# A change to a kernel

A Trainium2 kernel in raw Bass. Each change is traced through the code before it is run; then its result is given, and at the end why.

## The inputs

From the reference program:

~~~python
kernel_name = 'mk_conv_attn_hybrid_d2_conv_nchw512_r2_44bffa'
~~~

The reference program's inputs, by name, type and shape:

~~~text
x: float32 [4, 256, 32, 32]
L0_conv_wq: float32 [32, 256]
L0_conv_wk: float32 [32, 256]
L0_conv_wv: float32 [256, 256]
L0_conv_gamma: float32 [1]
L1_attn_gn_scale: float32 [256]
L1_attn_gn_bias: float32 [256]
L1_attn_w_qkv: float32 [256, 768]
L1_attn_b_qkv: float32 [768]
L1_attn_w_proj: float32 [256, 256]
L1_attn_b_proj: float32 [256]
L1_ffn_Wr: float32 [256, 8]
L1_ffn_br: float32 [8]
L1_ffn_W1: float32 [8, 256, 1024]
L1_ffn_b1: float32 [8, 1024]
L1_ffn_W2: float32 [8, 1024, 256]
L1_ffn_b2: float32 [8, 256]
~~~

## The kernel

This version passes the check below. Parts that the changes do not touch are left out, as marked.

~~~python
from contextlib import ExitStack
import numpy as np
import concourse.bass as bass
from concourse import mybir
F32 = mybir.dt.float32
F32R = mybir.dt.float32r
I32 = mybir.dt.int32
ALU = mybir.AluOpType
ACT = mybir.ActivationFunctionType
AX = mybir.AxisListType
P = 128
B, C, N = 4, 256, 1024
CT = C // P
NB = N // P
HALF = 512
D = 32
# ... lines 17 to 19 left out
E, H = 8, 1024
KC = H // P
TB = B * NB
TILES = TB + E - 1
# ... lines 24 to 35 left out
    def __init__(self, eng, sem, base=0):
        self.eng, self.sem, self.base, self.n = eng, sem, base, 0
# ... lines 38 to 42 left out
def raw(ap):
    return ap.bitcast(F32)
def flat(bank_pair):
    return bank_pair.rearrange("p a n -> p (a n)")
# ... lines 47 to 58 left out
class Phase:
    def __init__(self, nc, ctx, tag):
        self.nc, self.ctx, self.tag = nc, ctx, tag
    def sb(self, name, shape, dt=F32):
        return self.ctx.enter_context(self.nc.sbuf_tensor(self.tag + name, shape, dt))
    def ps(self, name, shape):
        return self.ctx.enter_context(self.nc.psum_tensor(self.tag + name, shape, F32))
# ... lines 66 to 70 left out
def layer_norm(nc, st, done, lnt, res, mv, var, rstd, tmp, blocks=range(NB)):
    some = slice(blocks[0], blocks[-1] + 1)
# ... lines 73 to 76 left out
        last = nc.vector.tensor_scalar(lnt[:, j, :], res[:, j, :], mv[:, j, 0:1], rstd[:, j:j + 1],
                                       ALU.subtract, ALU.mult)
    last.then_inc(done, 1)
def moments(nc, st, mv, bst, pause, blocks=range(NB), done=None):
    st.wait()
    nc.vector.memset(pause[:, :], 0.0)
    for j in blocks:
        aggregate = nc.vector.bn_aggr(mv[:, j, :], bst[:, j, :])
        if done is not None and j == NB - 1:
            aggregate.then_inc(done, 1)
# ... lines 87 to 90 left out
        last = nc.tensor.transpose(dst[:, j // 4, j % 4 * P:(j % 4 + 1) * P], blocks(j), ident[:, :])
# ... lines 92 to 103 left out
class Heads:
# ... lines 105 to 110 left out
        self.mrow = [self.sb(f"mrow_{x}", [NB, P], F32R) for x in ("hi", "lo")]
# ... lines 112 to 116 left out
    def sb(self, name, shape, dt=F32):
        return self.memory.enter_context(self.nc.sbuf_tensor("s_" + name, shape, dt, side="right"))
# ... lines 119 to 124 left out
    def load(self, sp, io, t, j):
# ... lines 126 to 128 left out
        for st, parts in zip(self.stk[s], ((q_hi, q_lo, q_hi), (k_hi, k_hi, k_lo))):
            for r, part in enumerate(parts):
                sp.dma_start(raw(st[r * D:(r + 1) * D, :]), part).then_inc(self.stack_in[s], 16)
        sp.dma_start(self.vh[s][:, :, :],
                     io["v_scr"][:, bass.ds(h, 1)].rearrange("p o (j d) -> p (o j) d", d=D)).then_inc(self.stack_in[s], 16)
    def maxima(self, pe, ps_m, g, s, nb, first=False):
        n_st, m_st = self.stk[s]
        for half in range(2):
# ... lines 137 to 141 left out
        for half in range(2):
# ... lines 143 to 145 left out
    def least(self, dve, t, j, first=False):
# ... lines 147 to 151 left out
    def max_turn(self, pe, dst, ident, t, j):
        pe.wait_ge(self.v_mh, SLOTS * t + j + 1)
        self.nc.tensor.transpose(dst[0:NB, 0:P], self.nmaxes[:, :], ident[:, :]).then_inc(self.pe_maxt, 1)
    def row_hi(self, act, src, t, j, first=False):
# ... lines 156 to 159 left out
    def row_lo(self, dve, src, t, j):
        dve.wait_ge(self.a_mrow, SLOTS * t + j + 1)
        self.nc.vector.tensor_tensor(self.mrow[1][:, :], src[0:NB, 0:P], raw(self.mrow[0][:, :]), ALU.subtract).then_inc(self.v_mrow, 1)
    def max_rows(self, sp, t, j):
        sp.wait_ge(self.v_mrow, SLOTS * t + j + 1)
        for part in range(2):
            sp.dma_start(raw(self.stk[j % SLOTS][0][STACK + part:STACK + part + 1, :]),
                         raw(self.mrow[part][:, :])).then_inc(self.maxrow_in[j % SLOTS], 16)
def conv_phase(nc, io, keep, hd):
    with ExitStack() as ctx:
        ph = Phase(nc, ctx, "a_")
        sb, ps, sem = ph.sb, ph.ps, ph.sems
        ident, gmat = keep["ident"], sb("gmat", [P, P])
        w_qk0, w_v0 = sb("w_qk0", [P, CT, 2 * D]), sb("w_v0", [P, CT, C])
        w_qk1, w_v1 = sb("w_qk1", [P, CT, 4, P]), sb("w_v1", [P, CT, C])
        w_qk1s = [sb(f"w_qk1_{x}", [P, CT, 4, P], F32R) for x in ("hi", "lo")]
        w_v1s = [sb(f"w_v1_{x}", [P, CT, C], F32R) for x in ("hi", "lo")]
        b_qk1, gnw = sb("b_qk1", [P, 4]), sb("gnw", [P, CT, 2])
        b_v1, b_pr, gamma = sb("b_v1", [P, C]), sb("b_pr", [P, C]), sb("gamma", [P, 1])
        x_c, x_t = sb("x_c", [P, CT, N]), [sb(f"x_t{k}", [P, NB, C]) for k in range(2)]
        res, lnt = [sb(f"res{k}", [P, NB, C]) for k in range(2)], sb("lnt", [P, NB, C])
# ... lines 181 to 185 left out
        expd = sb("expd", [P, NB, N])
        hi0, lo0 = sb("conv_hi", [2 * D, N], F32R), sb("conv_lo", [2 * D, N], F32R)
        hi = [sb(f"head_hi{s}", [P, N], F32R) for s in range(2)]
        lo = [sb(f"head_lo{s}", [P, N], F32R) for s in range(2)]
# ... lines 190 to 198 left out
        ps_e = [ps(f"ps_e{k}", [P, 2, HALF]) for k in range(2)]
# ... lines 200 to 205 left out
        spilled, v_stored = [sem(f"spilled{s}") for s in range(2)], hd.v_stored
# ... lines 207 to 212 left out
        v_lo, v_v1, v_sums, g_res = sem("v_lo", "v_v1", "v_sums", "g_res")
# ... lines 214 to 217 left out
        w2_hi = sb("w2_hi", [P, PIECE], F32R)
        w2_in, w2_lo_out = [sem(f"w2_in{k}") for k in range(2)], [sem(f"w2_lo_out{k}") for k in range(2)]
        w2_hi_out, g_whi, g_wlo = sem("w2_hi_out", "g_whi", "g_wlo")
# ... lines 221 to 227 stand in the diff
            (w_v1[:, :, :], io["w_v1"].rearrange("(t p) m -> p t m", p=P)),
            (b_qk1[:, :], io["b_qk1"]), (gnw[:, :, :], io["gnw"]),
            (b_v1[:, :], io["b_v1"].partition_broadcast(P)),
# ... lines 231 to 234 left out
        with nc.Block(no_gpsimd_drain=True) as block:
            @block.sync
            def _(sp):
                def image_in(b):
                    sp.dma_start(x_c[:, :, :], io["x_c"][b].rearrange("(t p) n -> p t n", p=P)).then_inc(xc_in, 16)
                def stacks(b):
# ... lines 241 to 245 left out
                    for st, parts in ((n_st, (k_hi, k_lo, k_hi)), (m_st, (q_hi, q_hi, q_lo))):
                        for r, part in enumerate(parts):
                            sp.dma_start(raw(st[r * D:(r + 1) * D, :]), raw(part)).then_inc(stack_in, 16)
                def max_rows(b):
                    sp.wait_ge(a_mrow, b + 1)
                    for part in range(2):
                        sp.dma_start(raw(stk[b % 2][0][STACK + part:STACK + part + 1, :]),
                                     raw(mrow[part * NB:(part + 1) * NB, :])).then_inc(maxrow_in, 16)
# ... lines 254 to 257 left out
                def heads_out(b):
                    for it in range(4):
                        g, k = it // 2, it % 2
# ... lines 261 to 269 stand in the diff
                    sp.dma_start(io["v_scr"][:, b * NH:(b + 1) * NH].rearrange("p h x -> p (h x)"),
                                 vhead[:, :, :, :].rearrange("p h j d -> p (h j d)")).then_inc(v_stored, 16)
                sp.dma_start(w_qk0[:, :, :], io["w_qk0"].rearrange("(t p) m -> p t m", p=P)).then_inc(qk0_in, 16)
                for half, arrived in enumerate((xc_half_in, xc_in)):
# ... lines 274 to 283 left out
                for b in range(B):
                    if b == 2:
                        for s in range(2):
                            sp.wait_ge(spilled[s], 64)
# ... lines 288 to 300 left out
                for s in range(2):
                    sp.wait_ge(spilled[s], 64 * B)
            @block.gpsimd
            def _(pool):
# ... lines 305 to 312 left out
                def w2_split(n):
# ... lines 314 to 320 left out
                    nc.gpsimd.tensor_tensor(w2_raw[:, k, :].bitcast(F32R), w2_raw[:, k, :], raw(w2_hi[:, :]), ALU.subtract).then_inc(g_wlo, 1)
                    pool.dma_start(io["w2_scr"][0, e][:, cols], raw(w2_hi[:, :])).then_inc(w2_hi_out, 16)
# ... lines 323 to 334 left out
                for b in range(B):
# ... lines 336 to 340 left out
                    for n, (normed, count, rows) in enumerate(parts):
                        pool.wait_ge(normed, count)
                        nc.gpsimd.tensor_tensor(r[:, rows, :], r[:, rows, :], lnt[:, rows, :], ALU.add).then_inc(g_res, 1)
# ... lines 344 to 346 left out
                    nc.gpsimd.tensor_tensor(r[:, :, :], r[:, :, :], over_blocks(b_pr[:, :], NB), ALU.add).then_inc(g_res, 1)
# ... lines 348 to 356 left out
            def _(act):
                def project(b):
# ... lines 359 to 361 left out
                    nc.scalar.activation(hi0[:, :], flat(ps_m[0:2 * D]), ACT.Copy).then_inc(a_hi0, 1)
# ... lines 363 to 373 left out
                def exponentials(b, after):
                    for m in range(NB):
# ... lines 376 to 378 left out
                        nc.scalar.activation(expd[:, m, :], flat(ps_e[m % 2]), ACT.Exp).then_inc(a_exp, 1)
                        if after and 1 <= m <= PIECES:
                            values_piece(b + 1, m - 1)
                def heads_in(b):
# ... lines 383 to 388 left out
                    for t in range(CT):
                        for h, done in ((h_hi, a_hhi), (h_c, a_h)):
                            nc.scalar.activation(h[:, t, :], flat(ps_e[t]), ACT.Identity,
# ... lines 392 to 400 stand in the diff
                    values_piece(0, n)
                act.wait_ge(consts_in, all_consts)
                nc.scalar.activation(w_qk1s[0][:, :, :, :].rearrange("p t g m -> p (t g m)"),
# ... lines 404 to 406 left out
                for b in range(-1, B):
                    if b >= 1:
                        heads_in(b - 1)
                    if b + 1 < B:
# ... lines 411 to 413 left out
                        exponentials(b + 1, after=(b + 2 < B))
                heads_in(B - 1)
            @block.tensor
            def _(pe):
# ... lines 418 to 454 left out
                def max_turn(b):
# ... lines 456 to 460 left out
                    nc.tensor.transpose(turned_max, raw(msplit[:, :]), ident[:, :]).then_inc(pe_maxt, 1)
# ... lines 462 to 487 left out
                def norms(b, part):
                    if part == 0:
                        pe.wait_ge(v_ln, b + 1)
                        for t in range(CT):
                            turn(nc, ps_e[t], lambda j: lnt[:, j, t * P:(t + 1) * P], ident).then_inc(pe_lnt, 1)
                    else:
                        if b + 2 < B:
                            pe.wait_ge(v_max, 2 * (NB * (b + 2) + part))
                        else:
                            pe.wait_ge(hd.v_max, 2 * (part if b < B - 1 else NB))
                        pe.wait_ge(*((v_gst, 2 * b + 2), (v_gdev, b + 1))[part - 1])
                        nc.tensor.matmul(sums, gmat[:, :], (mvc[:, :, 0], gw[:, :])[part - 1], start=True, stop=True).then_inc(pe_gn, 1)
                        pe.wait_ge(v_sums, 2 * b + part)
                def heads_qk(b, it):
                    pe.wait_ge(a_hhi, 2 * b + 2)
                    if it < CT:
                        pe.wait_ge(a_h, 2 * b + it + 1)
                    if b == 0 and it == 0:
                        pe.wait_ge(v_wlo, 2)
                    if it >= 2:
                        pe.wait_ge(v_lo, 4 * b + it - 1)
                    products = ((0, h_hi), (1, h_hi), (0, h_lo))
                    for i, (w, h) in enumerate(products):
                        if i == 2 and it == 0:
                            pe.wait_ge(v_hlo, 2 * b + 2)
                        for half in range(2):
                            for t in range(CT):
                                last = nc.tensor.matmul(ps_e[it % 2][:, half, :], w_qk1s[w][:, t, it, :],
# ... lines 516 to 518 left out
                def heads_v(b, q):
                    pe.wait_ge(v_lo, 4 * b + 3 + q)
                    for j in range(4):
                        toks = slice((4 * q + j) * P, (4 * q + j + 1) * P)
                        products = [(h[:, t, toks], w_v1s[w][:, t, :]) for h, w in ((h_hi, 0), (h_hi, 1), (h_lo, 0)) for t in range(CT)]
                        for i, (h, w) in enumerate(products):
                            last = nc.tensor.matmul(ps_e[q][:, j // 2, j % 2 * C:(j % 2 + 1) * C], h, w,
                                                    start=(i == 0), stop=(i == len(products) - 1))
                    last.then_inc(pe_v1, 1)
                def turn_half(half):
                    pe.wait_ge(*((v_lnh, 1), (v_ln, B))[half])
                    if half == 0:
# ... lines 531 to 537 stand in the diff
                        if g % NB == 0:
                            pe.wait_ge(*hd.loaded(hd.stack_in, 16 * STACK_DMAS, 0, g // NB))
                        if g == 0:
# ... lines 541 to 554 left out
                for b in range(-1, B):
                    for j in range(NB if b >= 0 else 0):
                        outputs(b, j)
                        if b:
                            for part, n in precedes.get(j, ()):
                                part(b - 1, n)
# ... lines 561 to 584 left out
                done = NB
# ... lines 586 to 598 left out
            def _(dve):
# ... lines 600 to 606 left out
                def project(b):
                    dve.wait_ge(a_hi0, b + 1)
                    nc.vector.tensor_tensor(lo0[:, :], flat(ps_m[0:2 * D]), raw(hi0[:, :]), ALU.subtract).then_inc(v_lo0, 1)
# ... lines 610 to 614 left out
                def split_max(b):
# ... lines 616 to 623 left out
                    nc.vector.tensor_tensor(msplit[:, NB:2 * NB], nmaxes[:, :], raw(msplit[:, 0:NB]), ALU.subtract).then_inc(v_split, 1)
                def residual(b, j):
# ... lines 626 to 634 left out
                    nc.vector.scalar_tensor_tensor(res[b % 2][:, j, :], ps_v[:, j % 2, 0:C], rg[:, :], x_t[b % 2][:, j, :],
                                                   ALU.mult, ALU.add).then_inc(v_res0, 1)
                    dve.wait_ge(v_res0, NB * b + j + 1)
                    st.did(nc.vector.bn_stats(bst[:, j, :], res[b % 2][:, j, :]))
                def norm_half(half):
                    b, blocks = B - 1, HALVES[half]
                    moments(nc, st, mv, bst, pause, blocks)
                    st.wait()
                    if half == 0:
                        dve.wait_ge(g_res, 2 * b - 1)
                    layer_norm(nc, st, (v_lnh, v_ln)[half], lnt, res[b % 2], mv, var, rstd, tmp, blocks)
# ... lines 646 to 651 left out
                def norms(b, part):
# ... lines 653 to 668 left out
                    elif part == 1:
# ... lines 670 to 672 left out
                        nc.vector.tensor_tensor(gdev[:, :], mvc[:, :, 0], mg[:, :], ALU.subtract).then_inc(v_gd1, 1)
# ... lines 674 to 676 left out
                        nc.vector.tensor_tensor(gw[:, :], gdev[:, :], mvc[:, :, 1], ALU.add).then_inc(v_gdev, 1)
                    else:
                        dve.wait_ge(pe_gn, 2 * b + 2)
                        nc.vector.tensor_scalar(var[:, 0:CT], sums, GN_EPS, None, ALU.add).then_inc(v_sums, 1)
# ... lines 681 to 686 left out
                        nc.vector.tensor_tensor(gab[:, 1, :], gnw[:, :, 1], tmp[:, 0:CT], ALU.subtract).then_inc(v_gab, 1)
                def split_weights():
                    for n, (w, s) in enumerate(((w_qk1, w_qk1s), (w_v1, w_v1s))):
                        flat_w = lambda x: x[:, :, :, :].rearrange("p t g m -> p (t g m)") if n == 0 else x[:, :, :].rearrange("p t m -> p (t m)")
                        dve.wait_ge(a_whi, n + 1)
                        nc.vector.tensor_tensor(flat_w(s[1]), flat_w(w), raw(flat_w(s[0])), ALU.subtract).then_inc(v_wlo, 1)
                def split_h(b):
                    for t in range(CT):
                        dve.wait_ge(a_hhi, 2 * b + t + 1)
                        dve.wait_ge(a_h, 2 * b + t + 1)
                        if b:
                            dve.wait_ge(pe_v1, 2 * b)
# ... lines 699 to 706 stand in the diff
                        dve.wait_ge(v_stored, 16 * b)
                    nc.vector.tensor_tensor(vhead[:, :, 4 * q:4 * q + 4, :].rearrange("p h j d -> p j h d"),
                                            flat(ps_e[q]).rearrange("p (j h d) -> p j h d", h=NH, d=D),
                                            b_v1[:, :].rearrange("p (o h d) -> p o h d", o=1, d=D).to_broadcast([P, 4, NH, D]),
                                            ALU.add).then_inc(v_v1, 1)
# ... lines 712 to 726 left out
                for b in range(B):
                    for j in range(NB):
                        if b:
                            for part, n in precedes.get(j, ()):
                                part(b - 1, n)
                        if b + 1 < B and not (b and j == NB - 1):
                            block_max(b + 1, j)
                            if j == NB - 1:
                                split_max(b + 1)
# ... lines 736 to 749 stand in the diff
                        project(b + 2)
                norm_half(1)
                hd.row_lo(dve, ps_v[:, 0, :], 0, 0)
                done = NB
                for n in range(3):
                    norms(B - 1, n)
                    more = TAIL_BLOCKS.get(("norms", n), 0)
                    head_blocks(done, more)
                    done += more
                split_h(B - 1)
                for n in range(4):
                    heads_qk(B - 1, n)
                    more = TAIL_BLOCKS.get(("qk", n), 0)
                    head_blocks(done, more)
                    done += more
                for n in range(2):
                    heads_v(B - 1, n)
def head_phase(nc, io, keep, sems, hd):
    with ExitStack() as ctx:
        ph = Phase(nc, ctx, "h_")
        sb, ps, sem = ph.sb, ph.ps, ph.sems
        HEADS = B * NH
        ident, ones = keep["ident"], sb("ones", [P, D])
        hd.slots(range(EARLY, SLOTS))
        stk, vh = hd.stk, hd.vh
        expd = sb("expd", [P, NB, N])
# ... lines 776 to 780 left out
        ps_m, ps_e = keep["ps_v0"], [keep["ps_v1"], ps("ps_e1", [P, 2, HALF])]
# ... lines 782 to 801 left out
        with nc.Block(no_gpsimd_drain=True) as block:
            @block.sync
            def _(sp):
                sp.dma_start(ones[:, :], io["allones"][:, 0:D]).then_inc(ones_in, 16)
                def head(t, j, first=False, left=SLOTS):
# ... lines 807 to 809 left out
                    if not first:
# ... lines 811 to 814 left out
                        if j == 2:
                            sp.dma_start(raw(keep["w2_hi"][:, bass.ds(t, 1)]).rearrange("p o k m -> p (o k m)"),
                                         io["w2_scr"][0, bass.ds(t, 1)].rearrange("o p m -> (o p) m")).then_inc(sems["w_in"], 16)
                            sp.dma_start(keep["w2_rest"][:, bass.ds(t, 1)].rearrange("p o k m -> p (o k m)"),
                                         io["w2"][bass.ds(t, 1)][:, :, SPLIT * C:KC * C].rearrange("o p m -> (o p) m")).then_inc(sems["w_in"], 16)
# ... lines 820 to 831 left out
            def _(pool):
                for s in range(EARLY, SLOTS):
                    nc.gpsimd.memset(raw(stk[s][1][STACK:ROWS, :]), 1.0).then_inc(g_set, 1)
                    pool.wait_ge(g_set, s - EARLY + 1)
                nc.gpsimd.memset(padding[:, 0:C], 0.0).then_inc(g_zero, 1)
                pool.dma_start(padding[:, C:C + 1].bitcast(I32), io["pad_id"]).then_inc(pad_in, 16)
# ... lines 838 to 840 left out
                def head(t, j, first=False, left=SLOTS):
# ... lines 842 to 844 left out
                    for m in range(1, ADDED):
# ... lines 846 to 851 left out
                        nc.gpsimd.tensor_tensor(total[:, :], (expd[:, 0, :] if m == 1 else total[:, :]), expd[:, m, :],
                                                ALU.add).then_inc(g_add, 1)
                stream(pool, head)
            @block.scalar
            def _(act):
# ... lines 857 to 861 left out
                def head(t, j, first=False, left=SLOTS):
                    h = SLOTS * t + j
                    for m in range(NB):
# ... lines 865 to 869 left out
                        nc.scalar.activation(expd[:, m, :], flat(ps_e[m % 2]), ACT.Exp, scale=SCALE).then_inc(a_exp, 1)
# ... lines 871 to 876 left out
                def values_in(i):
                    act.wait_ge(sems["pe_vt"], i + 1)
                    nc.scalar.activation(vals_c[:, i, :], flat(ps_m), ACT.Copy).then_inc(sems["a_vt"], 1)
# ... lines 880 to 882 left out
            def _(pe):
                nc.tensor.transpose(ps_o[1][:, 0:P], ident[:, :], ident[:, :]).then_inc(pe_ot, 1)
                nc.tensor.transpose(ps_o[1][:, 0:P], ident[:, :], ident[:, :]).then_inc(pe_sum, 1)
# ... lines 886 to 928 left out
                def head(t, j, first=False, left=SLOTS):
# ... lines 930 to 936 left out
                    def step_maxima(i):
                        ahead = 1 if i < 2 else 2
# ... lines 939 to 979 left out
            def _(dve):
# ... lines 981 to 992 left out
                def head(t, j, first=False, left=SLOTS):
                    h = SLOTS * t + j
                    for i in range(NB):
                        ahead = 1 if i < 2 else 2
# ... lines 997 to 1009 left out
READY_IMAGES = 2
READY = READY_IMAGES * NB - (E - 1)
SCANNED = 1
class Schedule:
    def __init__(self, nc, ctx):
        def sb(name, shape, dt=F32):
            return ctx.enter_context(nc.sbuf_tensor("tab_" + name, shape, dt))
        self.nc = nc
        self.v_step, self.v_experts, self.v_start = (ctx.enter_context(nc.semaphore(n)) for n in
# ... lines 1019 to 1023 left out
        self.over = self.tiled[:, 0:TB, :].rearrange("p t e -> p (t e)").rearrange("p (e t) -> p e t", t=TB)
# ... lines 1025 to 1035 left out
        over = self.over[:, :, 0:n]
# ... lines 1037 to 1088 left out
def rows_out(pool, io, keep, sems, b, which=range(NB)):
    done = sems["last_scattered" if b == B - 1 else "ready_scattered" if b < READY_IMAGES else "scattered"]
# ... lines 1091 to 1096 left out
def output_phase(nc, io, keep, sems):
    with ExitStack() as ctx:
        ph = Phase(nc, ctx, "c_")
        sb, ps, sem = ph.sb, ph.ps, ph.sems
        ident, b_rt, w_pr, w_rt, vals_t, lnt = (keep[n] for n in ("ident", "b_rt", "w_pr", "w_rt", "vals_t", "lnt"))
# ... lines 1102 to 1108 left out
        pos, prior = keep["pos"], keep["prior"]
# ... lines 1110 to 1120 left out
        t_stored, g_ids = sem("t_stored", "g_ids")
# ... lines 1122 to 1129 left out
        with nc.Block(no_gpsimd_drain=True) as block:
# ... lines 1131 to 1273 left out
            def _(dve):
# ... lines 1275 to 1280 left out
                def residual(b, q):
# ... lines 1282 to 1285 left out
                    nc.vector.tensor_tensor(half, flat(ps_v[q]).rearrange("p (j c) -> p j c", c=C), half, ALU.add).then_inc(v_res1, 1)
# ... lines 1287 to 1303 left out
                def router(b):
                    dve.wait_ge(pe_rtt, b + 1)
                    nc.vector.tensor_tensor(logits[:, :, :].rearrange("p (q a) e -> p q a e", a=2),
                                            ps_r[:, QUARTER:HALF].rearrange("p (a q x) -> p q a x", a=2, x=D)[:, :, :, 0:E],
                                            b_rt[:, :].rearrange("p (o u e) -> p o u e", o=1, u=1).to_broadcast([P, 4, 2, E]),
                                            ALU.add).then_inc(v_rt, 1)
# ... lines 1310 to 1317 left out
                def positions(b):
# ... lines 1319 to 1327 left out
                    nc.vector.tensor_tensor(prior[:, b + 1, :], prior[:, b, :], counted[:, :, NB - 1], ALU.add).then_inc(v_prior, 1)
# ... lines 1329 to 1352 left out
def expert_phase(nc, io, keep, sems):
    with ExitStack() as ctx:
        def sb(name, shape, dt=F32):
            return ctx.enter_context(nc.sbuf_tensor(name, shape, dt))
        def ps(name, shape):
            return ctx.enter_context(nc.psum_tensor(name, shape, F32))
        def sem(name):
            return ctx.enter_context(nc.semaphore(name))
        w2_hi, w2_lo, w2_rest, prior = keep["w2_hi"], keep["w2_lo"], keep["w2_rest"], keep["prior"]
        ident = keep["ident"]
        b1_t, b2_all = keep["b1_t"], keep["res0"]
        pad_pos = sb("pad_pos", [P, E], I32)
        schedule = keep["schedule"]
        start_i, texp_i, v_start, v_experts = schedule.start_i, schedule.texp_i, schedule.v_start, schedule.v_experts
# ... lines 1367 to 1381 stand in the diff
        v_xs, v_biased, v_rows, v_ys = sem("v_xs"), sem("v_biased"), sem("v_rows"), sem("v_ys")
        pe_xs, pe_hid, pe_ys = sem("pe_xs"), sem("pe_hid"), sem("pe_ys")
        a_gelu, a_hi, v_lo = sem("a_gelu"), sem("a_hi"), sem("v_lo")
        all_consts = 16 * len(TABLE_CONSTS)
        PAIRS = (TILES - 3) // 2
        EARLY_PAIRS = (READY - 3) // 2
        def pairs(eng, tile, first, end):
            with eng.Fori(first, end) as p:
                tile(2 * p + 1, parity=1)
                tile(2 * p + 2)
        def ends(tile):
# ... lines 1393 to 1399 stand in the diff
        with nc.Block() as block:
            @block.sync
            def _(sp):
                def load(i, k):
                    row = sp.value_load(start_i[0:1, bass.ds(i, 1)], min_val=0, max_val=E * REGION - P)
                    sp.dma_start(xs[k][:, :], io["xs_scr"][bass.ds(row, P), :]).then_inc(xs_in, 16)
                def weights(i, k):
                    e = sp.value_load(texp_i[0:1, bass.ds(i, 1)], min_val=0, max_val=E - 1)
                    sp.wait_ge(pe_hid, i - 1)
                    sp.dma_start(w1_now[k], io["w1"][bass.ds(e, 1)].rearrange("o (t p) m -> p (o t) m", p=P)).then_inc(w1_in[k], 16)
                def tokens(i, k):
                    sp.wait_ge(pe_xs, i - 1)
                    sp.wait_ge(g_taken, i - 1)
                    sp.wait_ge(xs_in, 16 * i)
                    load(i, k)
                def loads(first, end):
                    with sp.Fori(first, end) as p:
                        for k in range(2):
                            tokens(2 * p + 2 + k, k)
# ... lines 1419 to 1426 stand in the diff
                sp.wait_ge(v_start, 2)
                sp.wait_ge(v_experts, 2)
                loads(EARLY_PAIRS, PAIRS)
                tokens(TILES - 1, (TILES - 1) % 2)
                weights(TILES - 1, 0)
            @block.gpsimd
            def _(pool):
# ... lines 1434 to 1436 left out
                pool.wait_ge(sems["zeroed"], 16)
                def hold(n):
# ... lines 1439 to 1448 stand in the diff
                    nc.gpsimd.tensor_copy(ids[:, bass.ds(i, 1)], xs[k][:, C:C + 1].bitcast(I32)).then_inc(g_taken, 1)
                    pool.wait_ge(g_taken, i + 1)
                    hold(4)
# ... lines 1452 to 1491 stand in the diff
                dve.wait_ge(v_pad, 1)
                def expert(i):
                    return dve.value_load(texp_i[0:1, bass.ds(i, 1)], min_val=0, max_val=E - 1)
                def biased(i, k):
                    e = expert(i)
                    dve.wait_ge(pe_hid, i + 1)
                    blocks = flat(ps_h[k]).rearrange("p (k n) -> p k n", n=P)
                    nc.vector.tensor_tensor(blocks, blocks,
                                            b1_t[:, bass.ds(e, 1), :].rearrange("p o (k n) -> p (o k) n", n=1).to_broadcast([P, KC, P]),
                                            ALU.add).then_inc(v_biased, 1)
                def tokens(i):
                    dve.wait_ge(pe_xs, i + 1)
                    nc.vector.tensor_copy(xs_c[:, :, :], ps_x[:, 0:C].rearrange("p (t n) -> p t n", t=CT)).then_inc(v_xs, 1)
# ... lines 1505 to 1526 stand in the diff
                dve.wait_ge(bias_in, 32)
                tokens(0)
# ... lines 1529 to 1542 stand in the diff
                pe.wait_ge(sems["w_in"], 32 * E)
                def tokens(i, k):
                    pe.wait_ge(xs_in, 16 * i + 16)
                    for t in range(CT):
                        last = nc.tensor.transpose(ps_x[:, t * P:(t + 1) * P], xs[k][:, t * P:(t + 1) * P], ident[:, :])
                    last.then_inc(pe_xs, 1)
                def first_layer(i, k, nth, first=False):
                    pe.wait_ge(w1_in[k], 16 * nth)
# ... lines 1551 to 1558 left out
                def second_layer(i, k, first=False):
                    e = pe.value_load(texp_i[0:1, bass.ds(i, 1)], min_val=0, max_val=E - 1)
                    if not first:
                        pe.wait_ge(v_ys, i)
                    else:
                        pe.wait_ge(sems["lo_in"], 16 * E)
                    of = lambda w, c: w[:, bass.ds(e, 1), c, :].rearrange("p o n -> p (o n)")
                    pe.wait_ge(a_hi, i + 1)
                    for c in range(SPLIT):
                        for w in (w2_hi, w2_lo):
                            nc.tensor.matmul(ps_y[:, 0:C], hid_hi[k][:, c, :], of(w, c), start=(c == 0 and w is w2_hi), stop=False)
                    for c in range(SPLIT, KC):
                        nc.tensor.matmul(ps_y[:, 0:C], hid_t[k][:, c, :], of(w2_rest, c - SPLIT), start=False, stop=False)
                    pe.wait_ge(v_lo, i + 1)
# ... lines 1573 to 1575 left out
                def tile(i, parity=0, nth=1, first=False, next_tile=True, ahead=True):
                    if next_tile:
                        first_layer(i + 1, 1 - parity, nth, first)
                    if ahead:
                        tokens(i + 2, parity)
                    second_layer(i, parity, first)
                tokens(0, 0)
                pe.wait_ge(v_experts, 1)
                first_layer(0, 0, 1, first=True)
                tokens(1, 1)
                tile(0, first=True)
                for some in ((0, EARLY_PAIRS), (EARLY_PAIRS, PAIRS)):
                    if some[0]:
                        pe.wait_ge(v_experts, 2)
                    with pe.Fori(*some) as p:
                        tile(2 * p + 1, parity=1, nth=p + 2)
                        tile(2 * p + 2, nth=p + 2)
                tile(TILES - 2, parity=1, nth=TILES // 2 + 1, ahead=False)
                tile(TILES - 1, next_tile=False, ahead=False)
            @block.scalar
            def _(act):
                def gelu(i, k, first=False):
# ... lines 1598 to 1600 left out
                    nc.scalar.activation(hid_t[k].rearrange("p k n -> p (k n)"), flat(ps_h[k]), ACT.Gelu).then_inc(a_gelu, 1)
                    act.wait_ge(a_gelu, i + 1)
                    nc.scalar.activation(hid_hi[k][:, :, :], hid_t[k][:, 0:SPLIT, :], ACT.Copy).then_inc(a_hi, 1)
                def tile(i, parity=0, first=False, next_tile=True, ahead=True):
# ... lines 1605 to 1611 stand in the diff
                ends(tile)
def program(nc, io):
    for n, shape in (("qk_scr", [2, 2, B * NH, D, N]),
                     ("v_scr", [P, B * NH, NB * D]), ("r_scr", [B, N, C]), ("t_scr", [B * N + P, C]), ("xs_scr", [E * REGION, C + 1]),
                     ("w2_scr", [2, E, P, SPLIT * C])):
        io[n] = nc.dram_tensor(n, shape, F32, kind="Internal").ap()
    with ExitStack() as ctx:
        def kept(names):
            return {n: ctx.enter_context(nc.sbuf_tensor(n, shape, F32)) for n, shape in names}
        keep = kept((("ident", [P, P]), ("res0", [P, NB, C])))
# ... lines 1622 to 1624 left out
        sems = {n: ctx.enter_context(nc.semaphore(n)) for n in (
# ... lines 1626 to 1635 left out
        keep["token_id"] = ctx.enter_context(nc.sbuf_tensor("token_id", [P, TB], I32))
        until_turned = ctx.enter_context(ExitStack())
        keep["vals_t"] = until_turned.enter_context(nc.sbuf_tensor("vals_t", [P, B * CT, NB, P], F32))
# ... lines 1639 to 1649 left out
def kernel(**inputs):
# ... lines 1651 to 1658 left out
    part = _np.arange(P)
# ... lines 1660 to 1682 left out
    feed, io = {}, {}
# ... lines 1684 to 1686 left out
        io[name] = nc.dram_tensor(f"in_{name}", a.shape, _mybir.dt.from_np(a.dtype), kind="ExternalInput").ap()
# ... lines 1688 to 1692 left out
~~~

## The check

Each version is built for the chip and then run in the instruction-level simulator with its race detector on. The run must end, and the outputs must be finite and agree with the reference within bounds. A version can fail by a data race, a semaphore race, a deadlock, NaN or inf, wrong values, a read of memory that it has not written, or a refusal by the build. The simulator fills memory that was never written with NaN and refuses most reads of bytes that still belong to an earlier tile.

## Change 1, to the kernel above

~~~diff
--- before.py
+++ after.py
@@ -221,7 +221,11 @@
         HEAD_BLOCKS = (1, 1, 1, 1, 1, 1, 2, 0)
         TAIL_BLOCKS = {("norms", 2): 2, ("qk", 0): 1, ("qk", 1): 1, ("qk", 2): 1, ("qk", 3): 1}
         assert sum(HEAD_BLOCKS) == NB and NB + sum(TAIL_BLOCKS.values()) == LEAD
-        HALVES = (range(0, NB // 2), range(NB // 2, NB))
+        HALVES = (range(0, NB - 1), range(NB - 1, NB))
+        def spill(b, it):
+            if b == B - 1 and it >= 2:
+                return tuple(expd[:, 2 * (it - 2) + part, :].bitcast(F32R) for part in range(2))
+            return hi[it % 2][:, :], lo[it % 2][:, :]
         consts = [
             (ident[:, :], io["ident"]), (gmat[:, :], io["gmat"]),
             (w_qk1[:, :, :, :], io["w_qk1"].rearrange("(t p) g m -> p t g m", p=P)),
@@ -261,9 +265,9 @@
                         if b == B - 1 and it == 0:
                             hd.max_rows(sp, 0, 0)
                         sp.wait_ge(v_lo, 4 * b + it + 1)
-                        for part, s in enumerate((hi, lo)):
+                        for part, s in enumerate(spill(b, it)):
                             sp.dma_start(io["qk_scr"][k, part, b * NH + g * HG:b * NH + (g + 1) * HG].rearrange("h d n -> (h d) n"),
-                                         raw(s[it % 2][:, :])).then_inc(spilled[it % 2], 16)
+                                         raw(s)).then_inc(spilled[it % 2], 16)
                     if b + 2 < B:
                         max_rows(b + 2)
                     sp.wait_ge(v_v1, 2 * b + 2)
@@ -392,9 +396,9 @@
                                                  scale=gab[:, 0, t:t + 1], bias=gab[:, 1, t:t + 1]).then_inc(done, 1)
                     for it in range(4):
                         act.wait_ge(pe_qk1, 4 * b + it + 1)
-                        if b or it >= 2:
+                        if (b or it >= 2) and not (b == B - 1 and it >= 2):
                             act.wait_ge(spilled[it % 2], 64 * b + 32 * (it // 2))
-                        nc.scalar.activation(hi[it % 2][:, :], flat(ps_e[it % 2]), ACT.Identity,
+                        nc.scalar.activation(spill(b, it)[0], flat(ps_e[it % 2]), ACT.Identity,
                                              bias=b_qk1[:, it:it + 1]).then_inc(a_hi, 1)
                 project(0)
                 for n in range(PIECES):
@@ -531,7 +535,7 @@
                         pe.wait_ge(v_v1, 2 * (B - 1))
                     for t in range(CT):
                         for j in HALVES[half]:
-                            last = nc.tensor.transpose(ps_e[t][:, half, j % 4 * P:(j % 4 + 1) * P], lnt[:, j, t * P:(t + 1) * P], ident[:, :])
+                            last = nc.tensor.transpose(ps_e[t][:, j // 4, j % 4 * P:(j % 4 + 1) * P], lnt[:, j, t * P:(t + 1) * P], ident[:, :])
                         last.then_inc(pe_lnh, 1)
                 def head_blocks(first, n):
                     for g in range(first, first + n):
@@ -699,8 +703,8 @@
                         nc.vector.tensor_tensor(h_lo[:, t, :], h_c[:, t, :], raw(h_hi[:, t, :]), ALU.subtract).then_inc(v_hlo, 1)
                 def heads_qk(b, it):
                     dve.wait_ge(a_hi, 4 * b + it + 1)
-                    nc.vector.scalar_tensor_tensor(lo[it % 2][:, :], flat(ps_e[it % 2]), b_qk1[:, it:it + 1],
-                                                   raw(hi[it % 2][:, :]), ALU.add, ALU.subtract).then_inc(v_lo, 1)
+                    nc.vector.scalar_tensor_tensor(spill(b, it)[1], flat(ps_e[it % 2]), b_qk1[:, it:it + 1],
+                                                   raw(spill(b, it)[0]), ALU.add, ALU.subtract).then_inc(v_lo, 1)
                 def heads_v(b, q):
                     dve.wait_ge(pe_v1, 2 * b + q + 1)
                     if b:
@@ -736,14 +740,14 @@
                         if b == B - 1:
                             head_blocks(sum(HEAD_BLOCKS[:j]), HEAD_BLOCKS[j])
                         residual(b, j)
+                        if b == B - 1 and j == HALVES[0][-1]:
+                            norm_half(0)
                         if b:
                             for part, n in follows.get(j, ()):
                                 part(b - 1, n)
                             if b + 1 < B and j == NB - 2:
                                 block_max(b + 1, NB - 1)
                                 split_max(b + 1)
-                        if b == B - 1 and j == NB // 2 + 1:
-                            norm_half(0)
                     if b + 1 < B:
                         first_norm(b)
                     if b + 2 < B:
@@ -1367,15 +1371,17 @@
         xs, xs_c, w1_now = keep["xs"], sb("xs_c", [P, CT, P]), first_weights(keep)
         hid_t = [sb(f"hid{k}", [P, KC, P]) for k in range(2)]
         hid_hi, hid_lo = ([sb(f"hid_{x}{k}", [P, SPLIT, P], F32R) for k in range(2)] for x in ("hi", "lo"))
-        ys = sb("ys", [P, C])
-        ids, id_in, id_out = sb("ids", [P, TILES], I32), sb("id_in", [P, 1], I32), sb("id_out", [P, 1], I32)
+        ys = [sb(f"ys{k}", [P, C]) for k in range(2)]
+        ids = sb("ids", [P, TILES], I32)
+        id_in, id_out = ([sb(f"{n}{k}", [P, 1], I32) for k in range(2)] for n in ("id_in", "id_out"))
         t_rows, pause = [sb(f"t_rows{k}", [P, C]) for k in range(2)], sb("pause", [P, 5])
         ps_h = [ps(f"ps_h{k}", [P, 2, HALF]) for k in range(2)]
         ps_x, ps_y = ps("ps_x", [P, HALF]), ps("ps_y", [P, HALF])
         consts_in, bias_in = sems["table_in"], sems["bias_in"]
         scattered, last_scattered = sems["scattered"], sems["last_scattered"]
         xs_in, g_taken = sems["xs_in"], sem("g_taken")
-        t_in, out_stored, g_ids = sem("t_in"), sem("out_stored"), sem("g_ids")
+        t_in, out_stored = ([sem(f"{n}{k}") for k in range(2)] for n in ("t_in", "out_stored"))
+        g_ids = sem("g_ids")
         g_pause, padded = sem("g_pause"), sem("padded")
         v_pad = sem("v_pad")
         w1_in = [sems[f"w1_in{k}"] for k in range(2)]
@@ -1393,7 +1399,6 @@
             tile(TILES - 2, parity=1, ahead=False)
             tile(TILES - 1, next_tile=False, ahead=False)
         def pad_rows(eng, experts):
-            eng.wait_ge(v_pad, 1)
             for e in experts:
                 row = eng.value_load(pad_pos[0:1, e:e + 1], min_val=0, max_val=E * REGION - P)
                 eng.dma_start(io["xs_scr"][bass.ds(row, P), :], keep["padding"][:, :]).then_inc(padded, 16)
@@ -1419,8 +1424,12 @@
                             weights(2 * p + 2 + k, k)
                 e = sp.value_load(texp_i[0:1, 1:2], min_val=0, max_val=E - 1)
                 sp.dma_start(w1_now[1], io["w1"][bass.ds(e, 1)].rearrange("o (t p) m -> p (o t) m", p=P)).then_inc(w1_in[1], 16)
-                pad_rows(sp, range(0, E // 2))
-                loads(0, EARLY_PAIRS)
+                sp.wait_ge(v_pad, 1)
+                for i in range(2, READY - 1):
+                    tokens(i, i % 2)
+                    weights(i, i % 2)
+                    pad_rows(sp, range(i - 2, i - 1))
+                pad_rows(sp, range(READY - 3, E))
                 sp.wait_ge(padded, 16 * E)
                 sp.wait_ge(scattered, 16 * (B - 1 - READY_IMAGES) * NB)
                 sp.wait_ge(last_scattered, 16 * NB)
@@ -1439,10 +1448,10 @@
                     nc.gpsimd.tensor_tensor(pause[:, n:n + 1], pause[:, 0:1], pause[:, 0:1], ALU.add)
                 def gather(k):
                     pool.indirect_dma_start(t_rows[k][:, :], None, io["t_scr"][:, :],
-                                            bass.IndirectOffsetOnAxis(ap=id_in[:, :], axis=0)).then_inc(t_in, 16)
-                def scatter():
-                    pool.indirect_dma_start(io["out"][:, :], bass.IndirectOffsetOnAxis(ap=id_out[:, :], axis=0),
-                                            ys[:, :], None).then_inc(out_stored, 16)
+                                            bass.IndirectOffsetOnAxis(ap=id_in[k][:, :], axis=0)).then_inc(t_in[k], 16)
+                def scatter(k):
+                    pool.indirect_dma_start(io["out"][:, :], bass.IndirectOffsetOnAxis(ap=id_out[k][:, :], axis=0),
+                                            ys[k][:, :], None).then_inc(out_stored[k], 16)
                 def take(i, k):
                     pool.wait_ge(xs_in, 16 * i + 16)
                     hold(3)
@@ -1452,40 +1461,34 @@
                 def results(i, k, after=0):
                     pool.wait_ge(v_ys, i + 1)
                     hold(1)
-                    nc.gpsimd.tensor_copy(id_out[:, :], ids[:, bass.ds(i, 1)]).then_inc(g_ids, 1)
+                    nc.gpsimd.tensor_copy(id_out[k][:, :], ids[:, bass.ds(i, 1)]).then_inc(g_ids, 1)
                     if not after:
-                        nc.gpsimd.tensor_copy(id_in[:, :], ids[:, bass.ds(i + 2, 1)]).then_inc(g_ids, 1)
+                        nc.gpsimd.tensor_copy(id_in[k][:, :], ids[:, bass.ds(i + 2, 1)]).then_inc(g_ids, 1)
                     pool.wait_ge(g_ids, 2 * i + 4 - after)
                     hold(2)
-                    scatter()
+                    scatter(k)
                     if not after:
                         gather(k)
-                def done(i, after=0):
-                    pool.wait_ge(out_stored, 16 * i + 16)
-                    if not after:
-                        pool.wait_ge(t_in, 16 * i + 48)
                 def first_rows(i):
-                    nc.gpsimd.tensor_copy(id_in[:, :], ids[:, i:i + 1]).then_inc(g_ids, 1)
+                    nc.gpsimd.tensor_copy(id_in[i][:, :], ids[:, i:i + 1]).then_inc(g_ids, 1)
                     pool.wait_ge(g_ids, i + 1)
                     gather(i)
                 take(0, 0)
                 first_rows(0)
                 take(1, 1)
                 rows_out(pool, io, keep, sems, B - 1, range(0, 4))
-                pool.wait_ge(t_in, 16)
                 first_rows(1)
                 take(2, 0)
                 rows_out(pool, io, keep, sems, B - 1, range(4, NB))
-                pool.wait_ge(t_in, 32)
                 with pool.Fori(0, PAIRS) as p:
                     for k in range(2):
                         results(2 * p + k, k)
                         take(2 * p + k + 3, 1 - k)
-                        done(2 * p + k)
                 for i in range(TILES - 3, TILES):
                     after = max(i + 3 - TILES, 0)
                     results(i, i % 2, after)
-                    done(i, after)
+                for k in range(2):
+                    pool.wait_ge(out_stored[k], 16 * ((TILES + 1 - k) // 2))
             @block.vector
             def _(dve):
                 nc.vector.tensor_copy(pad_pos[:, :], prior[:, B, :]).then_inc(v_pad, 1)
@@ -1505,22 +1508,22 @@
                 def rest(i, k):
                     dve.wait_ge(a_hi, i + 1)
                     nc.vector.tensor_tensor(hid_lo[k][:, :, :], hid_t[k][:, 0:SPLIT, :], raw(hid_hi[k][:, :, :]), ALU.subtract).then_inc(v_lo, 1)
-                def result(i, k, first=False):
+                def result(i, k, nth):
                     e = expert(i)
-                    dve.wait_ge(t_in, 16 * i + 16)
+                    dve.wait_ge(t_in[k], 16 * nth + 16)
                     nc.vector.tensor_tensor(t_rows[k][:, :], t_rows[k][:, :], b2_all[:, bass.ds(e, 1), :].rearrange("p o n -> p (o n)"),
                                             ALU.add).then_inc(v_rows, 1)
                     dve.wait_ge(pe_ys, i + 1)
-                    if not first:
-                        dve.wait_ge(out_stored, 16 * i)
+                    if not isinstance(nth, int) or nth:
+                        dve.wait_ge(out_stored[k], 16 * nth)
                     dve.wait_ge(v_rows, i + 1)
-                    nc.vector.tensor_tensor(ys[:, :], ps_y[:, 0:C], t_rows[k][:, :], ALU.add).then_inc(v_ys, 1)
-                def tile(i, parity=0, first=False, next_tile=True, ahead=True):
+                    nc.vector.tensor_tensor(ys[k][:, :], ps_y[:, 0:C], t_rows[k][:, :], ALU.add).then_inc(v_ys, 1)
+                def tile(i, parity=0, nth=0, next_tile=True, ahead=True):
                     if next_tile:
                         biased(i + 1, 1 - parity)
                     if ahead:
                         tokens(i + 2)
-                    result(i, parity, first)
+                    result(i, parity, nth)
                     if next_tile:
                         rest(i + 1, 1 - parity)
                 dve.wait_ge(v_experts, 1)
@@ -1529,14 +1532,18 @@
                 biased(0, 0)
                 tokens(1)
                 rest(0, 0)
-                tile(0, first=True)
+                tile(0)
                 for n in range(2):
                     schedule.late(dve, keep, prior[:, B, :], n)
-                    tile(n + 1, parity=1 - n)
-                pairs(dve, tile, 1, EARLY_PAIRS)
-                dve.wait_ge(v_experts, 2)
-                pairs(dve, tile, EARLY_PAIRS, PAIRS)
-                ends(tile)
+                    tile(n + 1, parity=1 - n, nth=n)
+                for some in ((1, EARLY_PAIRS), (EARLY_PAIRS, PAIRS)):
+                    if some[0] == EARLY_PAIRS:
+                        dve.wait_ge(v_experts, 2)
+                    with dve.Fori(*some) as p:
+                        tile(2 * p + 1, parity=1, nth=p)
+                        tile(2 * p + 2, nth=p + 1)
+                tile(TILES - 2, parity=1, nth=TILES // 2 - 1, ahead=False)
+                tile(TILES - 1, nth=TILES // 2, next_tile=False, ahead=False)
             @block.tensor
             def _(pe):
                 pe.wait_ge(consts_in, all_consts)
@@ -1605,7 +1612,6 @@
                     if next_tile:
                         gelu(i + 1, 1 - parity, first)
                 act.wait_ge(v_experts, 1)
-                pad_rows(act, range(E // 2, E))
                 gelu(0, 0, first=True)
                 tile(0, first=True)
                 pairs(act, tile, 0, PAIRS)
~~~

### Trace

1. Hunks in order.
- `HALVES` becomes blocks 0..6 and 7; a new `spill(b, it)` picks `expd` blocks for b=3, it≥2, otherwise `hi`/`lo`.
- The sp spill DMAs take their source from `spill`; semaphore `spilled[it % 2]`.
- The ACT head copy writes `spill(b, it)[0]`, and the `spilled` wait is dropped for b=3, it≥2.
- `turn_half` indexes PSUM bank `j // 4` of `ps_e[t]`.
- DVE `heads_qk` writes `spill(...)[1]` and reads `spill(...)[0]`.
- `norm_half(0)` moves to j=6, ahead of `follows`.
- The expert phase doubles `ys`, `id_in`, `id_out`, `t_in`, `out_stored`.
- `pad_rows` loses its wait, and all of it goes to sp, interleaved with unrolled loads.
- Pool `gather`/`scatter`/`results` are indexed by k, and `done` and two `t_in` waits are removed.
- DVE `result` takes `nth`; its loops are written out. ACT loses its pads.

2. Spill into `expd`. For it=2 the blocks are 0 and 1, for it=3 they are 2 and 3, each [P, N], the same shape as `hi[it % 2][:, :]`. The bitcast to F32R is a 4-byte view, and SBUF is a legal output for ACT and DVE. Who still reads `expd`? PE reads it in `outputs(3, j)`. ACT writes only after `act.wait_ge(pe_qk1, 4 * b + it + 1)`, and PE issues `heads_qk(3, it)` after the outputs. The PSUM page says matmuls complete in program order, so those reads are over. ACT's own `exponentials` of image 3 precede `heads_in(3)` in its code.

3. DVE side. `dve.wait_ge(a_hi, 4 * b + it + 1)` orders the ACT write before the read of part 0, and part 1 is a separate block. sp waits `v_lo >= 4b+it+1` before both DMAs. No buffer is shared between it=0 and it=2, so the dropped WAR wait has nothing left to guard.

4. Can the two its now mix counts on `spilled[0]`? Thresholds up to 192 are met by images 0..2. The dropped threshold was 224, and the remaining wait is `64 * B` = 256, the full total: 4 images × 2 its × 2 DMAs × 16. No printed wait sits at an intermediate value, and that full-total wait keeps `expd` alive until the DMAs finish.

5. Normalisation split. `norm_half(0)` runs after `residual(3, 6)`, so bst blocks 0..6 exist, and `moments` begins with `st.wait()`. `norm_half(1)` takes block 7 after the loop. `slice(blocks[0], blocks[-1] + 1)` gives 0:7 and 7:8. `lnt` is guarded by `dve.wait_ge(g_res, 2 * b - 1)` = 5, the first add of image 2 (2 increments per image). The Pool `parts` lines are left out; row groups cut at 4 or at 7 would both be normalised by the time of their waits.

6. `turn_half(0)` now writes bank 0 columns 0..511 and bank 1 columns 0..383 of both `ps_e`. Bank 1 is newly touched early. Is its last reader done? `pe.wait_ge(v_v1, 2 * (B - 1))` = 6 means `heads_v(2, 1)` has finished reading, and that reader takes all of `flat(ps_e[q])`. Half 1 writes bank 1 columns 384..511. Transposes accumulate nothing, and ACT reads the flat pair. Both halves still give 2 increments of `pe_lnh`.

7. Could the later `v_lnh` form a cycle? PE would have to reach `turn_half(0)` before `outputs(3, 6)`. The call site is among left-out lines. Its `v_v1` >= 6 wait needs `heads_v(2, 1)` already issued by PE, which points to a late place. No printed line shows a cycle; this stays as uncertainty.

8. Early loads: READY = 16-7 = 9, EARLY_PAIRS = 3. The old loop covered i=2..7; `range(2, READY - 1)` covers 2..7 with k=i%2, in the same tokens-then-weights order. The late loop starts at p=3, i=8. Pads: i=2 gives expert 0, i=7 gives expert 5, then range(6, 8), so 8 in all, and `padded` reaches 128 = 16*E. `v_pad` is awaited once on sp before the first register load of `pad_pos`. ACT has no remaining pad access. The early waits (tokens 7: `pe_xs` >= 6, `g_taken` >= 6) need only tiles already loaded, so moving the pads later blocks nothing.

9. Pool first trips. `first_rows(0)` gives g_ids 1, `first_rows(1)` gives 2 and uses `id_in[1]`, so dropping the wait on gather 0 is harmless: different ids, rows and semaphore. `results(0, 0)`: g_ids 3, 4, wait 4. It overwrites `id_in[0]`, whose gather ended because `v_ys` >= 1 follows DVE's `t_in[0]` >= 16. `results(2, 0)` overwrites `id_out[0]`; `v_ys` >= 3 follows DVE's wait `out_stored[0]` >= 16 (tile 2, nth=1).

10. Last trips. TILES=39, PAIRS=18: the loop does results 0..35 and takes 3..38. i=36: after 0, wait 76 = 2+37*2. i=37: wait 77, count 77. i=38: wait 78, count 78. Final waits: `out_stored[0]` 16*20 (even tiles 0..38), `out_stored[1]` 16*19. Both agree.

11. DVE `nth` must be i//2. Tile 0: 0. Tiles 1, 2: n=0, 1. Loop p=1: tile 3 nth 1, tile 4 nth 2. Middle p=10: tile 21 nth 10, tile 22 nth 11. Tile 37: 39//2-1 = 18. Tile 38: 19. For a register `nth`, `not isinstance(nth, int)` selects the wait. `v_experts` 2 is awaited before p=3, as before. At most one gather and one scatter per k is in flight, so neither semaphore mixes increments.

12. Scatters of tiles i and i+1 may now overlap in time: result(i+1) waits for the other semaphore. The DMA page gives no order between them. Real token rows are unique within one tile. Do padding rows collide? Every pad carries the same `pad_id`, so two adjacent tiles with padding could name the same spare rows of `io["out"]`. Its shape and the pad ids are left out, so an overlap cannot be fixed from printed lines. Values in spare rows would not reach the compared result, but a row-exact detector could object.

13. Space: `ys` grows by 1 KiB and the ids by a few bytes; the total cannot be formed. sp's unrolled code adds register loads, and the Trainium skill names no limit for them.

14. Weighing. Every printed count closes. The riskiest new access is the ACT write into `expd`, closed by the `pe_qk1` wait. What remains open is overlapping scatters on padding rows, then the unseen place of `turn_half(0)`. The forecast is a pass, with a data race as the main alternative.

Verdict before the run: it passes the check (chance of passing: 66 in 100).

### Result

The version failed with a data race.

~~~text
RaceCondition: Single-core race (core 0)
WRITE(out_tokens) without proper synchronization with prior op WRITE(out_tokens) that updates out_stored1 to 288, but this WRITE only waited on out_stored1 >= 272. Both are SDMA packets (numbered per (queue, engine) ring, over the whole run, in the order their producers registered them): prior is packet #186 on SWDGE queue 0 (qPoolDynamic) engine 0; current is packet #188 on SWDGE queue 0 (qPoolDynamic) engine 0: same ring (engine 0), but no packet from #186 up to (not including) #188 carries DMB or WB, and a bit on the later packet itself orders nothing before it. Remedy: DMB or WB on the ear [cut]
Prior Instruction I-7083 :  PL DMACopy out=[dt.float32@out_tokens_set:[[256, 4224], [1, 256]]] in=[dt.float32@ys1_set:[[256, 128], [1, 256]], dt.int32@id_out1_set:[[1, 128], [1, 1]], R[Pool_last_index_7081]] queue=qPoolDynamic mode=Copy oob_is_err=True cce_op=AluOpType.bypass single_packet=False ant_dge_precooked=False  update:S[out_stored1]+=16
Current Instruction I-7112 :  PL DMACopy out=[dt.float32@out_tokens_set:[[256, 4224], [1, 256]]] in=[dt.float32@ys0_set:[[256, 128], [1, 256]], dt.int32@id_out0_set:[[1, 128], [1, 1]], R[Pool_last_index_7110]] queue=qPoolDynamic mode=Copy oob_is_err=True cce_op=AluOpType.bypass single_packet=False ant_dge_precooked=False  update:S[out_stored0]+=16
~~~

## Trying a fix

Step 12 found it. The prior `ys1` scatter, raising `out_stored1` to 288 = 16*18, is tile 35; the current `ys0` scatter is tile 36, behind only tile 35's wait, 272 = 16*17. Each scatter needs its predecessor's full count, 8*i + 8*k on the other parity.

~~~diff
--- before.py
+++ after.py
@@ -1466,4 +1466,5 @@
                         nc.gpsimd.tensor_copy(id_in[k][:, :], ids[:, bass.ds(i + 2, 1)]).then_inc(g_ids, 1)
                     pool.wait_ge(g_ids, 2 * i + 4 - after)
+                    pool.wait_ge(out_stored[1 - k], 8 * i + 8 * k)
                     hold(2)
                     scatter(k)
~~~

For i = 2p the wait is 16p, for i = 2p+1 it is 16p+16: exactly the scatters of the other parity already issued, so it orders every neighbouring pair and cannot deadlock. Tile 0 waits for 0, tile 36 for 288, tile 38 for 304. The buffers, gathers and final totals stay as they were. Remaining risks are the zero wait, one more register expression on Pool, and a fault hidden behind this one; all look small. Chance of passing: 88 in 100.

The patched version passed the check.

The run confirms that ordering each scatter behind its predecessor clears the message, with no second fault in the check; the patched version was not run on a chip. The patch cures the fault. It gives up the overlap of neighbouring scatters, for tiles without padding too. The doubled buffers stay, and Pool now waits just before the next scatter instead of after each tile. No other printed place needs mending.

## Why change 1 failed

The Trainium skill's page on DMA states the rule: DMAs on one queue or engine are not ordered as writes, and only the full completion count shows that the data has landed. Before the change two waits gave that order: Pool's `pool.wait_ge(out_stored, 16 * i + 16)` in `done`, and DVE's `dve.wait_ge(out_stored, 16 * i)` before it refilled the one `ys`. The change removed the first and split the second by parity.

On a chip the order would be just as open (not run). Whether any compared byte changes is not settled by the printed lines; with only spare rows shared, likely none.

The trace in hindsight. Step 12 reached the right pair of writes and then let it go: "an overlap cannot be fixed from printed lines". Step 1 had listed `done` as removed, but no step asked what `pool.wait_ge(out_stored, 16 * i + 16)` ordered besides buffer reuse. Doubling `ys` and `id_out` doubles the sources and leaves one destination. `t_scr` with B*N + P rows suggested that padding goes to P shared spare rows, while 39 tiles carry 32 tiles' worth of tokens. That was enough to rank the race first. The message gives the whole output as the range of both scatters, and the pad ids stand in left-out lines, so that the shared rows include the padding rows is inferred.

The counts in steps 10 and 11 are right.

To carry over. When a change double-buffers the source of a scatter and splits its completion semaphore by parity, check which wait still orders scatter i before scatter i+1 on the shared destination, padding rows included; the same DMA queue gives no such order.
